# A change to a kernel

A Trainium2 kernel in raw Bass. Each change is traced through the code before it is run; then its result is given, and at the end why.

## The inputs

From the reference program:

~~~python
kernel_name = 'mk_prb_d1_jaxref_r8_3a9162'
~~~

The reference program's inputs, by name, type and shape:

~~~text
L0_attn_x: float32 [8, 512, 128]
L0_attn_norm_w: float32 [128]
L0_attn_in_proj_w: float32 [512, 128]
L0_attn_conv_w: float32 [256, 1, 4]
L0_attn_conv_b: float32 [256]
L0_attn_x_proj_w: float32 [40, 256]
L0_attn_dt_proj_w: float32 [256, 8]
L0_attn_dt_proj_b: float32 [256]
L0_attn_A_log: float32 [256, 16]
L0_attn_D_param: float32 [256]
L0_attn_out_proj_w: float32 [128, 256]
L0_ffn_w_router: float32 [8, 128]
L0_ffn_w_gate: float32 [8, 128, 352]
L0_ffn_w_up: float32 [8, 128, 352]
L0_ffn_w_down: float32 [8, 352, 128]
~~~

## The kernel

This version passes the check below. Parts that the changes do not touch are left out, as marked.

~~~python
import numpy as np
import concourse.bass as bass
from concourse import mybir
from contextlib import ExitStack
FP32 = mybir.dt.float32
ALU = mybir.AluOpType
ACT = mybir.ActivationFunctionType
AX = mybir.AxisListType
def build(nc, x, norm_w, w_in, conv_w, conv_b, x_proj, x_proj_r, dt_proj, dt_b, a_log, d_par, w_out,
          w_router, w_gate, w_up, w_down, ident, rank8, before, steps, x_slots, y_slots, out):
    P = 128
    NB, T, H = 8, 512, 128
    TT = T // P
    NT = NB * TT
    NH = 2
    C = NH * P
    S = 16
    K = conv_w.shape[0]
    R = dt_proj.shape[0]
    E, F = w_gate.shape[0], w_gate.shape[2]
    FC = [(f, min(128, F - f)) for f in range(0, F, 128)]
    NJ = 72
    assert NJ * P >= 2 * NT * P + E * (P - 1) and x_slots.shape[0] == NJ * P
    MB = NJ // (NB - 2)
    ND = 4
    NG = 4
    LN_EPS = 1e-5
    RMS_EPS = float(np.finfo(np.float32).eps)
    ST_LN, ST_RMS, ST_NORM, ST_TOP, ST_SEL, ST_SLOT, ST_TILE = 7, 15, 20, 33, 34, 55, 59
    ctx = ExitStack()
    with ctx:
        def sb(name, shape, dt=FP32):
            return ctx.enter_context(nc.sbuf_tensor(name, shape, dt))
        def sem(name):
            return ctx.enter_context(nc.semaphore(name))
# ... lines 36 to 39 left out
        wz_sb = sb("wz_sb", [P, C])
# ... lines 41 to 48 left out
        wo_sb = sb("wo_sb", [P, NH, H])
# ... lines 50 to 64 left out
        xhT = sb("xhT", [P, NB, T + K - 1])
# ... lines 66 to 94 left out
        u_sb = [sb(f"u_sb{i}", [P, NH, T]) for i in range(2)]
        zs_sb = sb("zs_sb", [P, NH, T])
        delta = [sb(f"delta{i}", [P, NH, T]) for i in range(2)]
        duT = [sb(f"duT{i}", [P, TT, C]) for i in range(2)]
        bc_sb = [sb(f"bc_sb{i}", [P, TT, 2 * S]) for i in range(2)]
        sp_m = sb("sp_m", [P, NH, T])
        sp_y = sb("sp_y", [P, NH, T])
        sp_l = sb("sp_l", [P, NH, T])
        sp_d = sb("sp_d", [P, NH, T])
        du = sp_d
# ... lines 105 to 114 left out
        bank = [ctx.enter_context(nc.psum_tensor(f"bank{i}", [P, 512], FP32)) for i in range(8)]
        DBU = bank[0:2]
        HT = [bank[2 + q][:, :].rearrange("p (a c) -> p a c", a=2) for q in range(2)]
        YB = bank[2:4]
        FB = bank[4:6]
        GB, UB = bank[6], bank[7]
        TB = (bank[0:2], bank[6:8])
        names = """in_small in_taps in_x0 in_x1 in_x2 in_x3 in_moe fill w_scaled ones xn_c rk_mm scat xs_in0 xs_in1 xt_mm xt_rdy th_rdy ga_rdy hid_rdy hq_mm hq_rdy dn_mm ys_rdy ys_out0 ys_out1 gat0 gat1 gat2 gat3 comb dbuT_a sp_corr a_ready stats_bn st rms_rt xn_w xh_w xn_pe xnT_a xnT_c xh_pe xhT_c
                   lgmm lg_c rt exp_rt rt_p x_pad acc_w g_mm u_mm
                   dbuT_p dbu_rdy da_rdy h_rdy ht_rdy y_acc
                   xc_mm u_rdy v_mm v_out bc_mm bc_rdy z_mm z_rdy sp_exp sp_ln
                   sp_pool sp_w wdt_mm wdt_rdy delta_rdy du_rdy dut_mm dut_rdy yb_mm g_sum g_rdy o_mm o_rdy o_out pool_go""".split()
        s = {k: sem(k) for k in names}
        BEGIN = {"o_mm": 1, "hid_rdy": 1, "hq_rdy": 1, "dn_mm": 1, "u_mm": 1, "ga_rdy": 1, "hq_mm": 1, "ys_rdy": 1,
                 "ys_out0": 16, "ys_out1": 16, "xh_pe": 2, "xn_pe": 2, "xnT_a": 2, "xhT_c": 2, "lgmm": 2 * TT}
        def begin(eng, *mine):
            for name in mine:
                eng.sem_inc(s[name], BEGIN[name])
        def wait(eng, name, val):
            val = val + BEGIN.get(name, 0)
            if isinstance(val, int) and val <= 0:
                return
            eng.wait_ge(s[name], val)
        MOE = [k for k in range(S) if k % 4 != 3]
        assert len(MOE) == MB and MB % 2 == 0
        def tile_of(b, k):
            return (b - 1) * MB + sum(m < k for m in MOE)
        def par_of(k):
            return sum(m < k for m in MOE) % 2
        def half_of(b, k):
            return (b - 1) * (MB // 2) + sum(m < k for m in MOE) // 2
        block = ctx.enter_context(nc.Block())
        x_v = x.rearrange("(n p) h -> p n h", p=P)
        out_v = out.rearrange("(n p) h -> p n h", p=P)
        SMALL = 16 * 15
        NX, XT = 4, NT // 4
        zblk = g_sb[:, 0, 0:P]
        @block.sync
        def _(sp):
            begin(sp, "ys_out0", "ys_out1")
            for i in range(NX):
                sp.dma_start(x_sb[:, i * XT:(i + 1) * XT, :], x_v[:, i * XT:(i + 1) * XT, :]).then_inc(s[f"in_x{i}"], 16)
            sp.wait_ge(s["ones"], 3)
            sp.wait_ge(s["in_small"], SMALL)
            sp.wait_ge(s[f"in_x{NX - 1}"], 16)
            sp.dma_start(x_slots.rearrange("(p a) h -> p (a h)", p=P).rearrange("p (r c) -> p r c", c=P),
                         zblk[:, :].unsqueeze(1).to_broadcast([P, NJ, P])).then_inc(s["fill"], 16)
            sp.dma_start(wg_sb[:, :, :], w_gate.rearrange("e h f -> h e f")).then_inc(s["in_moe"], 16)
            sp.dma_start(wu_sb[:, :, :], w_up.rearrange("e h f -> h e f")).then_inc(s["in_moe"], 16)
            for c, (f0, fn) in enumerate(FC):
                sp.dma_start(wd_sb[0:fn, :, c, :], w_down[:, f0:f0 + fn, :].rearrange("e f h -> f e h")).then_inc(s["in_moe"], 16)
            def load(j, q):
                wait(sp, "xt_mm", j - 1)
                sp.dma_start(xs[q][:, :], x_slots[bass.ds(j * P, P), :]).then_inc(s[f"xs_in{q}"], 16)
            def store(j, q):
                wait(sp, "ys_rdy", j + 1)
                sp.dma_start(y_slots[bass.ds(j * P, P), :], ys[q][:, :]).then_inc(s[f"ys_out{q}"], 16)
            sp.wait_ge(s["scat"], 16 * 2 * NT)
            load(0, 0)
            load(1, 1)
            store(0, 0)
            with sp.Fori(1, NJ // 2) as i:
                load(2 * i, 0)
                store(2 * i - 1, 1)
                load(2 * i + 1, 1)
                store(2 * i, 0)
            store(NJ - 1, 1)
            for b in range(NB):
                if b < NB - 1:
                    sp.wait_ge(s["comb"], 2 * TT * (b + 1))
                else:
                    sp.wait_ge(s["o_rdy"], NB)
                sp.dma_start(out_v[:, b * TT:(b + 1) * TT, :], acc[:, b * TT:(b + 1) * TT, :]).then_inc(s["o_out"], 16)
            sp.wait_ge(s["o_out"], 16 * NB)
        @block.scalar
        def _(act):
            begin(act, "hq_rdy", "ys_rdy", "xnT_a", "xhT_c")
            for dst, src in ((id_sb[:, :], ident), (rank_sb[:, :], rank8), (nw_sb[:, :], norm_w), (win_sb[:, :], w_in),
                             (cb_sb[:, :], conv_b), (dtb_sb[:, :], dt_b), (d_sb[:, :], d_par), (dtw_sb[:, :], dt_proj),
                             (wr_sb[:, :], w_router), (xp_sb[:, :, :], x_proj), (xr_sb[:, :], x_proj_r), (wo_sb[:, :, :], w_out),
                             (a_sb[:, :, :], a_log), (before_sb[:, :], before), (steps_sb[:, :], steps)):
                act.dma_start(dst, src).then_inc(s["in_small"], 16)
# ... lines 197 to 203 left out
            def turned(b, q):
                bn, bh = TB[q]
                wait(act, "xn_pe", b + 1)
                wait(act, "lgmm", TT * (b - 1))
                nc.scalar.activation(xnT_st[q], bn[:, :], ACT.Copy).then_inc(s["xnT_a"], 1)
                wait(act, "xh_pe", b + 1)
                nc.scalar.activation(xhT[:, bass.ds(b, 1), K - 1:], bh[:, :], ACT.Copy).then_inc(s["xhT_c"], 1)
            turned(0, 0)
            turned(1, 1)
            act.wait_ge(s["wdt_mm"], 1)
            nc.scalar.activation(wdt_sb[:, :, :].rearrange("p a c -> p (a c)"), bank[3][:, :], ACT.Copy).then_inc(s["wdt_rdy"], 1)
            with act.Fori(1, NB // 2) as j:
                turned(2 * j, 0)
# ... lines 217 to 219 left out
            def decay(b, q, k):
                n = b * S + k
                for hf in range(NH):
                    wait(act, "h_rdy", 2 * (n - ND) + hf + 1)
                    if k == 0 and hf == 0:
                        act.wait_ge(s["delta_rdy"], b + 1)
                    nc.scalar.activation(da[k % ND][:, hf, :], delta[q][:, hf, :], ACT.Exp,
                                         scale=a_sb[:, hf, k:k + 1]).then_inc(s["da_rdy"], 1)
            def scaled(b, q, k):
                wait(act, "dbu_rdy", 2 * (b * S + k - 1))
                if k == 0:
                    act.wait_ge(s["dut_rdy"], 2 * b + 2)
                for t in range(TT):
                    last = nc.scalar.activation(dbuT[k % 2][:, t, :], duT[q][:, t, :], ACT.Copy,
                                                scale=bc_sb[q][:, t, k:k + 1])
                last.then_inc(s["dbuT_a"], 1)
            def step(b, q, k, more, moe, edge):
                if k + 2 < S:
                    decay(b, q, k + 2)
                elif more:
                    decay(b + 1, 1 - q, k + 2 - S)
                if edge and k + 1 < S:
                    scaled(b, q, k + 1)
                if moe:
                    experts(b, k)
                if more:
                    front(b + 1, 1 - q, k)
                if k == 12:
                    z_gate(b)
            def z_gate(b):
                wait(act, "g_rdy", 2 * b)
                for hf in range(NH):
                    act.wait_ge(s["z_mm"], 2 * b + hf + 1)
                    nc.scalar.activation(zs_sb[:, hf, :], FB[hf][:, :], ACT.Silu).then_inc(s["z_rdy"], 1)
            def experts(b, k):
                j, here, prev = tile_of(b, k), k in MOE, k - 1 in MOE
                if prev:
                    wait(act, "hq_mm", j)
                    wait(act, "dn_mm", j - 1)
                    nc.scalar.activation(hidT[:, :, :].rearrange("p c t -> p (c t)"), GB[:, 0:len(FC) * P],
                                         ACT.Copy).then_inc(s["hq_rdy"], 1)
                if here:
                    act.wait_ge(s["xt_mm"], j + 1)
                    wait(act, "u_mm", j)
                    nc.scalar.activation(xT[:, :], UB[:, 0:P], ACT.Copy).then_inc(s["xt_rdy"], 1)
                if prev:
                    q = 1 - par_of(k) if here else par_of(k - 1)
                    wait(act, "dn_mm", j)
                    wait(act, f"ys_out{q}", 16 * half_of(b, k - 1))
                    nc.scalar.activation(ys[q][:, :], UB[:, 0:H], ACT.Copy).then_inc(s["ys_rdy"], 1)
                if here:
                    act.wait_ge(s["g_mm"], j + 1)
                    wait(act, "ga_rdy", j)
                    nc.scalar.activation(th[:, :], GB[:, 0:F], ACT.Tanh, scale=0.5).then_inc(s["th_rdy"], 1)
            def front(b, q, k):
                if k == 5:
                    wait(act, "g_sum", 2 * (b - 1))
                    wait(act, "du_rdy", b - 1)
                    for hf in range(NH):
                        act.wait_ge(s["xc_mm"], 2 * b + hf + 1)
                        nc.scalar.activation(u_sb[q][:, hf, :], FB[hf][:, :], ACT.Silu,
                                             bias=cb_sb[:, hf:hf + 1]).then_inc(s["u_rdy"], 1)
                if k in (7, 8):
                    hf = k - 7
                    if hf == 0:
                        wait(act, "delta_rdy", b)
                    act.wait_ge(s["v_mm"], 2 * b + hf + 1)
                    nc.scalar.activation(sp_m[:, hf, :], FB[hf][:, :], ACT.Relu, bias=dtb_sb[:, hf:hf + 1])
                    nc.scalar.activation(sp_y[:, hf, :], FB[hf][:, :], ACT.Abs,
                                         bias=dtb_sb[:, hf:hf + 1]).then_inc(s["v_out"], 1)
                    act.wait_ge(s["v_out"], 2 * b + hf + 1)
                    nc.scalar.activation(sp_y[:, hf, :], sp_y[:, hf, :], ACT.Exp, scale=-1.0).then_inc(s["sp_exp"], 1)
                if k == 9:
                    act.wait_ge(s["bc_mm"], b + 1)
                    nc.scalar.activation(bc_sb[q][:, :, :], FB[0][:, 0:TT * 2 * S].rearrange("p (t c) -> p t c", t=TT),
                                         ACT.Copy).then_inc(s["bc_rdy"], 1)
                if k == 10:
                    act.wait_ge(s["sp_w"], b + 1)
                    nc.scalar.activation(sp_l[:, :, :], sp_d[:, :, :], ACT.Ln).then_inc(s["sp_ln"], 1)
                if k == 14:
                    for i in range(2):
                        act.wait_ge(s["dut_mm"], 2 * b + i + 1)
                        nc.scalar.activation(duT[q][:, 2 * i:2 * i + 2, :], FB[1 - i][:, :].rearrange("p (a c) -> p a c", a=2),
                                             ACT.Copy).then_inc(s["dut_rdy"], 1)
            for k in range(S):
                front(0, 0, k)
            decay(0, 0, 0)
            decay(0, 0, 1)
            scaled(0, 0, 0)
            for k in range(S):
                step(0, 0, k, True, False, True)
            with act.Fori(0, (NB - 2) // 2) as j:
                for k in range(S):
# ... lines 313 to 319 left out
        def _(pool):
            with nc.allow_non_contiguous_dma(reason="taps over all partitions"):
                pool.dma_start(cw_sb[:, :, :].rearrange("p k c -> p (k c)"),
                               conv_w.rearrange("(a k) c -> a (k c)", a=1).to_broadcast([P, K * C])).then_inc(s["in_taps"], 16)
            nc.gpsimd.memset(xhT[:, :, 0:K - 1], 0.0).then_inc(s["x_pad"], 1)
            nc.gpsimd.memset(ones_sb[:, :], 1.0).then_inc(s["ones"], 1)
            nc.gpsimd.memset(zero_sb[:, :], 0.0).then_inc(s["ones"], 1)
            nc.gpsimd.memset(zblk, 0.0).then_inc(s["ones"], 1)
            pool.wait_ge(s["in_small"], SMALL)
            pool.wait_ge(s["in_taps"], 16)
            pool.wait_ge(s["a_ready"], 1)
            nc.gpsimd.tensor_scalar(a_sb[:, :, :], a_sb[:, :, :], -1.0, 1.0, ALU.mult, ALU.mult).then_inc(s["w_scaled"], 1)
            nc.gpsimd.tensor_scalar(wz_sb[:, :], win_sb[:, C:2 * C], nw_sb[:, 0:1], 1.0, ALU.mult, ALU.mult).then_inc(s["w_scaled"], 1)
            nc.gpsimd.tensor_scalar(wk_sb[:, 0, :], win_sb[:, 0:C], nw_sb[:, 0:1], 1.0, ALU.mult, ALU.mult).then_inc(s["w_scaled"], 1)
            pool.wait_ge(s["w_scaled"], 3)
            for k in range(K - 1, -1, -1):
                nc.gpsimd.tensor_tensor(wk_sb[:, k, :], wk_sb[:, 0, :], cw_sb[:, k, :], ALU.mult).then_inc(s["w_scaled"], 1)
            with pool.Fori(0, NB) as b:
                pool.wait_ge(s["xn_w"], b * TT + TT)
                nc.gpsimd.tensor_tensor(acc[:, bass.ds(b * TT, TT), :], x_sb[:, bass.ds(b * TT, TT), :],
                                        xn_all[:, bass.ds(b * TT, TT), :], ALU.add).then_inc(s["acc_w"], 1)
            def step(b, q, k, more, back, edge):
                n = b * S + k
                if not edge:
                    pool.wait_ge(s["dbu_rdy"], 2 * (n - 1))
                    if k == 0:
                        pool.wait_ge(s["dut_rdy"], 2 * b + 2)
                    pool.sem_inc(s["pool_go"], 1)
                    for t in range(TT):
                        last = nc.gpsimd.tensor_scalar(dbuT[k % 2][:, t, :], duT[q][:, t, :], bc_sb[q][:, t, k:k + 1], 1.0,
                                                       ALU.mult, ALU.mult)
                    last.then_inc(s["dbuT_p"], 1)
                if back and k == 2:
                    gate(b - 1, 1 - q)
                if more:
                    front(b + 1, 1 - q, k)
            def gate(b, q):
                for hf in range(NH):
                    pool.wait_ge(s["g_sum"], 2 * b + hf + 1)
                    if hf == 0:
                        pool.wait_ge(s["z_rdy"], 2 * b + 2)
                    nc.gpsimd.tensor_tensor(g_sb[:, hf, :], g_sb[:, hf, :], zs_sb[:, hf, :], ALU.mult).then_inc(s["g_rdy"], 1)
            def front(b, q, k):
                if k == 11:
                    pool.wait_ge(s["sp_corr"], b + 1)
                    nc.gpsimd.tensor_tensor(sp_m[:, :, :], sp_m[:, :, :], sp_y[:, :, :], ALU.subtract).then_inc(s["sp_pool"], 1)
                if k == 12:
                    pool.wait_ge(s["sp_pool"], b + 1)
                    pool.wait_ge(s["sp_ln"], b + 1)
                    wait(pool, "da_rdy", 2 * S * (b - 1))
                    nc.gpsimd.tensor_tensor(delta[q][:, :, :], sp_l[:, :, :], sp_m[:, :, :], ALU.add).then_inc(s["delta_rdy"], 1)
                    pool.wait_ge(s["delta_rdy"], b + 1)
                    nc.gpsimd.tensor_tensor(du[:, :, :], delta[q][:, :, :], u_sb[q][:, :, :], ALU.mult).then_inc(s["du_rdy"], 1)
            NSC = 8
            def scatter(n0, n1):
                for n in range(n0, n1):
                    for c in range(2):
                        nc.gpsimd.indirect_dma_start(x_slots, bass.IndirectOffsetOnAxis(ap=slot[:, c, n:n + 1], axis=0),
                                                     xn_all[:, n, :], None).then_inc(s["scat"], 16)
            def gather(n):
                wait(pool, "comb", 2 * (n - NG + 1))
                for c in range(2):
                    nc.gpsimd.indirect_dma_start(yg[:, n % NG, c, :], None, y_slots,
                                                 bass.IndirectOffsetOnAxis(ap=slot[:, c, n:n + 1], axis=0)).then_inc(s[f"gat{n % NG}"], 16)
            for k in range(S):
                front(0, 0, k)
            pool.wait_ge(s["st"], ST_SLOT)
            pool.wait_ge(s["fill"], 16)
            scatter(0, NSC)
            for k in range(S):
                step(0, 0, k, True, False, True)
                if k < 12:
                    scatter(NSC + k, NSC + k + 1)
            scatter(NSC + 12, NT)
            with pool.Fori(0, (NB - 2) // 2) as j:
                for k in range(S):
                    step(2 * j + 1, 1, k, True, True, False)
                for k in range(S):
                    step(2 * j + 2, 0, k, True, True, False)
            wait(pool, "ys_out0", 16 * NJ // 2)
            wait(pool, "ys_out1", 16 * NJ // 2)
            for k in range(S):
                step(NB - 1, 1, k, False, True, True)
                gather(2 * k)
                gather(2 * k + 1)
            gate(NB - 1, 1)
        @block.vector
        def _(dve):
            begin(dve, "hid_rdy", "ga_rdy")
            cnt = [0]
            def st(ins):
                cnt[0] += 1
                ins.then_inc(s["st"], 1)
                dve.wait_ge(s["st"], cnt[0])
# ... lines 414 to 420 left out
            def inverse_root(dst, roots):
                dve.wait_ge(s["rms_rt"], roots)
                st(nc.vector.reciprocal(dst[:, :], root[:, :]))
                st(nc.vector.tensor_tensor(a[:, :], dst[:, :], dst[:, :], ALU.mult))
                st(nc.vector.tensor_tensor(a[:, :], a[:, :], v1[:, :], ALU.mult))
                st(nc.vector.tensor_scalar(a[:, :], a[:, :], -0.5, 1.5, ALU.mult, ALU.add))
                st(nc.vector.tensor_tensor(dst[:, :], dst[:, :], a[:, :], ALU.mult))
# ... lines 428 to 441 left out
            def norm(b, q):
                for t in range(TT):
                    i = b * TT + t
                    nc.vector.tensor_scalar(xn_all[:, bass.ds(i, 1), :], x_sb[:, bass.ds(i, 1), :], mean[:, bass.ds(i, 1)],
                                            rstd[:, bass.ds(i, 1)], ALU.subtract, ALU.mult).then_inc(s["xn_w"], 1)
                wait(dve, "xh_pe", b - 1)
                for t in range(TT):
                    i = b * TT + t
                    dve.wait_ge(s["xn_w"], i + 1)
                    nc.vector.tensor_scalar(xh_st[q][:, t, :], xn_all[:, bass.ds(i, 1), :], rms[:, bass.ds(i, 1)], None,
                                            ALU.mult).then_inc(s["xh_w"], 1)
# ... lines 453 to 508 left out
            def scans(b, k):
                n = b * S + k
                for hf in range(NH):
                    dve.wait_ge(s["da_rdy"], 2 * n + hf + 1)
                    dve.wait_ge(s["dbu_rdy"], 2 * n + hf + 1)
                    if hf == 0:
                        wait(dve, "ht_rdy", 2 * (n - 1))
                    nc.vector.tensor_tensor_scan(h_sb[k % 2][:, hf, :], da[k % ND][:, hf, :], DBU[hf][:, :], 0.0,
                                                 ALU.mult, ALU.add).then_inc(s["h_rdy"], 1)
            def sums(b, q, k):
                n = b * S + k
                for t in range(TT):
                    if t % 2 == 0:
                        dve.wait_ge(s["ht_rdy"], 2 * n + t // 2 + 1)
                    ct = bc_sb[q][:, t, S + k:S + k + 1]
                    if k == 0:
                        if t == 0:
                            wait(dve, "yb_mm", 2 * b)
                        nc.vector.tensor_scalar(y_sb[:, t, :], HT[t // 2][:, t % 2, :], ct, None,
                                                ALU.mult).then_inc(s["y_acc"], 1)
                    else:
                        dve.wait_ge(s["y_acc"], TT * (n - 1) + t + 1)
                        nc.vector.scalar_tensor_tensor(y_sb[:, t, :], HT[t // 2][:, t % 2, :], ct, y_sb[:, t, :],
                                                       ALU.mult, ALU.add).then_inc(s["y_acc"], 1)
            def skip(b, q):
                wait(dve, "o_mm", b)
                for hf in range(NH):
                    dve.wait_ge(s["yb_mm"], 2 * b + hf + 1)
                    nc.vector.scalar_tensor_tensor(g_sb[:, hf, :], u_sb[q][:, hf, :], d_sb[:, hf:hf + 1], YB[hf][:, :],
                                                   ALU.mult, ALU.add).then_inc(s["g_sum"], 1)
            def store(b):
                wait(dve, "o_mm", b + 1)
                a_b = acc[:, bass.ds(b * TT, TT), :]
                nc.vector.tensor_tensor(a_b, GB[:, :].rearrange("p (t c) -> p t c", t=TT), a_b,
                                        ALU.add).then_inc(s["o_rdy"], 1)
            def experts(b, k):
                j = tile_of(b, k)
                dve.wait_ge(s["th_rdy"], j + 1)
                wait(dve, "hid_rdy", j)
                nc.vector.scalar_tensor_tensor(ga[:, :], th[:, :], 1.0, GB[:, 0:F], ALU.add, ALU.mult).then_inc(s["ga_rdy"], 1)
                wait(dve, "ga_rdy", j + 1)
                wait(dve, "u_mm", j + 1)
                wait(dve, "hq_mm", j)
                nc.vector.tensor_tensor(hid[:, :], ga[:, :], UB[:, 0:F], ALU.mult).then_inc(s["hid_rdy"], 1)
            def combine(n):
                dve.wait_ge(s[f"gat{n % NG}"], 32 * (n // NG + 1))
                if n < NT - TT:
                    dve.wait_ge(s["o_rdy"], n // TT + 1)
                for c, p in enumerate((p1, p2)):
                    if c:
                        dve.wait_ge(s["comb"], 2 * n + 1)
                    nc.vector.scalar_tensor_tensor(acc[:, n, :], yg[:, n % NG, c, :], p[:, n:n + 1], acc[:, n, :],
                                                   ALU.mult, ALU.add).then_inc(s["comb"], 1)
            def soft(b):
                dve.wait_ge(s["sp_exp"], 2 * b + 2)
                wait(dve, "dut_mm", 2 * b)
                nc.vector.tensor_scalar(sp_d[:, :, :], sp_y[:, :, :], 1.0, None, ALU.add).then_inc(s["sp_w"], 1)
                dve.wait_ge(s["sp_w"], b + 1)
                nc.vector.scalar_tensor_tensor(sp_y[:, :, :], sp_d[:, :, :], -1.0, sp_y[:, :, :], ALU.add,
                                               ALU.subtract).then_inc(s["sp_corr"], 1)
            def step(b, q, k, more, back, moe):
                scans(b, k)
                if back and k == 1:
                    skip(b - 1, 1 - q)
                if back and k == 4:
                    store(b - 1)
                if k > 0:
                    sums(b, q, k - 1)
                elif back:
                    sums(b - 1, 1 - q, S - 1)
                if moe and k in MOE:
                    experts(b, k)
                if more and k == 9:
                    soft(b + 1)
                if not more and k > 0:
                    combine(2 * k - 2)
                    combine(2 * k - 1)
            soft(0)
            for k in range(S):
                step(0, 0, k, True, False, False)
            with dve.Fori(0, (NB - 2) // 2) as j:
                for k in range(S):
                    step(2 * j + 1, 1, k, True, True, True)
                for k in range(S):
                    step(2 * j + 2, 0, k, True, True, True)
            for k in range(S):
                step(NB - 1, 1, k, False, True, False)
            sums(NB - 1, 1, S - 1)
            combine(NT - 2)
# ... lines 598 to 602 left out
        def _(pe):
            begin(pe, "o_mm", "dn_mm", "u_mm", "hq_mm", "xh_pe", "xn_pe", "lgmm")
            MM = nc.tensor.matmul
            pe.wait_ge(s["in_small"], SMALL)
            def turn(b, q):
# ... lines 608 to 621 left out
                for t in range(TT):
                    MM(bank[2][:, bass.ds((b * TT + t) * E, E)], xnT_st[q][:, t * P:(t + 1) * P], wr_sb[:, :],
                       start=True, stop=True).then_inc(s["lgmm"], 1)
            turn(0, 0)
            turn(1, 1)
            for hf in range(NH):
                last = MM(bank[3][:, hf * C:(hf + 1) * C], xr_sb[:, hf * P:(hf + 1) * P], dtw_sb[:, :], start=True, stop=True)
            last.then_inc(s["wdt_mm"], 1)
            for b in range(2, NB):
                turn(b, b % 2)
            def dbu_turn(b, k, edge):
                n = b * S + k
                if edge:
                    pe.wait_ge(s["dbuT_a"], n + 1 if b == 0 else n + 1 - (NB - 2) * S)
                else:
                    pe.wait_ge(s["dbuT_p"], n + 1 - S)
                for hf in range(NH):
                    wait(pe, "h_rdy", 2 * (n - 1) + hf + 1)
                    for t in range(TT):
                        last = nc.tensor.transpose(DBU[hf][:, t * P:(t + 1) * P], dbuT[k % 2][:, t, hf * P:(hf + 1) * P], id_sb[:, :])
                    last.then_inc(s["dbu_rdy"], 1)
            def h_turn(b, k):
                n = b * S + k
                pe.wait_ge(s["h_rdy"], 2 * n + 2)
                if k == 0:
                    wait(pe, "g_sum", 2 * b)
                for i in range(2):
                    wait(pe, "y_acc", TT * (n - 1) + 2 * i + 2)
                    for t in (2 * i, 2 * i + 1):
                        for hf in range(NH):
                            last = nc.tensor.transpose(HT[i][:, t % 2, hf * P:(hf + 1) * P], h_sb[k % 2][:, hf, t * P:(t + 1) * P], id_sb[:, :])
                    last.then_inc(s["ht_rdy"], 1)
            TAPS = {0: ((0, 0), (0, 1)), 1: ((0, 2),), 2: ((0, 3), (1, 0)), 3: ((1, 1),), 4: ((1, 2), (1, 3))}
            def front(b, q, k):
                for hf, tap in TAPS.get(k, ()):
                    if hf == 0 and tap == 0:
                        wait(pe, "dut_rdy", 2 * b)
                    last = MM(FB[hf][:, :], wk_sb[:, tap, hf * P:(hf + 1) * P], xhT[:, bass.ds(b, 1), tap:tap + T],
                              start=(tap == 0), stop=(tap == K - 1))
                    if tap == K - 1:
                        last.then_inc(s["xc_mm"], 1)
                if k in (6, 7):
                    hf = k - 6
                    if hf == 0:
                        pe.wait_ge(s["u_rdy"], 2 * b + 2)
                        pe.wait_ge(s["wdt_rdy"], 1)
                    for c in range(NH):
                        last = MM(FB[hf][:, :], wdt_sb[:, c, hf * P:(hf + 1) * P], u_sb[q][:, c, :], start=(c == 0), stop=(c == 1))
                    last.then_inc(s["v_mm"], 1)
                if k == 8:
                    pe.wait_ge(s["v_out"], 2 * b + 1)
                    for t in range(TT):
                        for hf in range(NH):
                            last = MM(FB[0][:, t * 2 * S:(t + 1) * 2 * S], u_sb[q][:, hf, t * P:(t + 1) * P], xp_sb[:, hf, R:],
                                      start=(hf == 0), stop=(hf == 1))
                    last.then_inc(s["bc_mm"], 1)
                if k == 13:
                    pe.wait_ge(s["du_rdy"], b + 1)
                    wait(pe, "z_rdy", 2 * b)
                    for i in range(2):
                        for t in (2 * i, 2 * i + 1):
                            for hf in range(NH):
                                last = nc.tensor.transpose(FB[1 - i][:, (t % 2) * C + hf * P:(t % 2) * C + (hf + 1) * P],
                                                           du[:, hf, t * P:(t + 1) * P], id_sb[:, :])
                        last.then_inc(s["dut_mm"], 1)
            def z_mm(b, more):
                if more:
                    pe.wait_ge(s["bc_rdy"], b + 2)
                    pe.wait_ge(s["v_out"], 2 * b + 4)
                for hf in range(NH):
                    MM(FB[hf][:, :], wz_sb[:, hf * P:(hf + 1) * P], xhT[:, bass.ds(b, 1), K - 1:], start=True,
                       stop=True).then_inc(s["z_mm"], 1)
            def y_turn(b):
                pe.wait_ge(s["y_acc"], TT * S * (b + 1))
                for hf in range(NH):
                    for t in range(TT):
                        last = nc.tensor.transpose(YB[hf][:, t * P:(t + 1) * P], y_sb[:, t, hf * P:(hf + 1) * P], id_sb[:, :])
                    last.then_inc(s["yb_mm"], 1)
            def project(b):
                pe.wait_ge(s["g_rdy"], 2 * b + 2)
                for t in range(TT):
                    for hf in range(NH):
                        last = MM(GB[:, t * H:(t + 1) * H], g_sb[:, hf, t * P:(t + 1) * P], wo_sb[:, hf, :],
                                  start=(hf == 0), stop=(hf == 1))
                last.then_inc(s["o_mm"], 1)
            def hidden_turn(j):
                wait(pe, "hid_rdy", j)
                for c, (f0, fn) in enumerate(FC):
                    last = nc.tensor.transpose(GB[0:fn, c * P:(c + 1) * P], hid[:, f0:f0 + fn], id_sb[:, :])
                last.then_inc(s["hq_mm"], 1)
            def slots_turn(b, k):
                j, q = tile_of(b, k), par_of(k)
                pe.wait_ge(s[f"xs_in{q}"], 16 * (half_of(b, k) + 1))
                wait(pe, "hid_rdy", j)
                if k - 1 not in MOE:
                    wait(pe, "ys_rdy", j)
                nc.tensor.transpose(UB[:, 0:P], xs[q][:, :], id_sb[:, :]).then_inc(s["xt_mm"], 1)
            def expert(j):
                return nc.tensor.value_load(texp[0:1, bass.ds(j, 1)], min_val=0, max_val=E - 1)
            def down(j, e, here):
                wait(pe, "hq_rdy", j)
                if here:
                    pe.wait_ge(s["xt_rdy"], j + 1)
                for c, (f0, fn) in enumerate(FC):
                    last = MM(UB[:, 0:H], hidT[0:fn, c, :], wd_sb[0:fn, bass.ds(e, 1), c, :], start=(c == 0),
                              stop=(c == len(FC) - 1))
                last.then_inc(s["dn_mm"], 1)
            def gate_up(j, e):
                pe.wait_ge(s["xt_rdy"], j + 1)
                wait(pe, "hq_rdy", j)
                MM(GB[:, 0:F], xT[:, :], wg_sb[:, bass.ds(e, 1), :], start=True, stop=True).then_inc(s["g_mm"], 1)
                wait(pe, "ys_rdy", j)
                MM(UB[:, 0:F], xT[:, :], wu_sb[:, bass.ds(e, 1), :], start=True, stop=True).then_inc(s["u_mm"], 1)
            def step(b, q, k, more, back, moe, edge):
                here, prev = moe and k in MOE, moe and k - 1 in MOE
                j = tile_of(b, k)
                dbu_turn(b, k, edge)
                if back and k == 1:
                    y_turn(b - 1)
                elif k > 0:
                    h_turn(b, k - 1)
                elif back:
                    h_turn(b - 1, S - 1)
                if prev:
                    hidden_turn(j)
                if here:
                    slots_turn(b, k)
                if more:
                    front(b + 1, 1 - q, k)
                if k == 11:
                    z_mm(b, more)
                if prev:
                    down(j, expert(j - 1), here)
                if back and k == 1:
                    h_turn(b, 0)
                if back and k == 3:
                    project(b - 1)
                if here:
                    if k == 4:
                        pe.wait_ge(s["o_rdy"], b)
                    gate_up(j, expert(j))
            pe.wait_ge(s["w_scaled"], 7)
            wait(pe, "xhT_c", NB)
            pe.wait_ge(s["x_pad"], 1)
            for k in range(S):
                front(0, 0, k)
                if k == 5:
                    pe.wait_ge(s["st"], ST_SEL)
                    pe.wait_ge(s["ones"], 1)
                    sel_v = sel[:, :, :].rearrange("p n e -> p (n e)")
                    MM(bank[2][:, 0:NT * E], before_sb[:, :], sel_v, start=True, stop=True).then_inc(s["rk_mm"], 1)
                    MM(bank[2][:, NT * E:2 * NT * E], ones_sb[:, :], sel_v, start=True, stop=True).then_inc(s["rk_mm"], 1)
            pe.wait_ge(s["st"], ST_TILE)
            for k in range(S):
# ... lines 776 to 787 left out
_IN = ["x", "norm_w", "w_in", "conv_w", "conv_b", "x_proj", "x_proj_r", "dt_proj", "dt_b", "a_log", "d_par", "w_out",
       "w_router", "w_gate", "w_up", "w_down", "ident", "rank8", "before", "steps"]
def kernel(L0_attn_x, L0_attn_norm_w, L0_attn_in_proj_w, L0_attn_conv_w, L0_attn_conv_b, L0_attn_x_proj_w,
# ... lines 791 to 794 left out
    def halves(a):
        a = np.asarray(a)
        return a.reshape(2, 128, -1).transpose(1, 0, 2)
    arrays = {
# ... lines 799 to 815 left out
        "rank8": np.tile(8.0 - np.arange(8, dtype=np.float32), (128, 1)),
        "before": np.triu(np.ones((128, 128), np.float32), 1),
        "steps": np.tile(np.concatenate([128 * np.arange(32), np.arange(72)]).astype(np.float32), (128, 1)),
# ... lines 819 to 821 left out
    for name in _IN:
        a = np.ascontiguousarray(arrays[name])
        sent[f"in_{name}"] = a
        args.append(nc.dram_tensor(f"in_{name}", a.shape, mybir.dt.from_np(a.dtype), kind="ExternalInput").ap())
    out = nc.dram_tensor("out", (4096, 128), FP32, kind="ExternalOutput").ap()
    x_slots = nc.dram_tensor("x_slots", (72 * 128, 128), FP32, kind="Internal").ap()
    y_slots = nc.dram_tensor("y_slots", (72 * 128, 128), FP32, kind="Internal").ap()
# ... lines 829 to 832 left out
~~~

## The check

Each version is built for the chip and then run in the instruction-level simulator with its race detector on. The run must end, and the outputs must be finite and agree with the reference within bounds. A version can fail by a data race, a semaphore race, a deadlock, NaN or inf, wrong values, a read of memory that it has not written, or a refusal by the build. The simulator fills memory that was never written with NaN and refuses most reads of bytes that still belong to an earlier tile.

## Change 1, to the kernel above

~~~diff
--- before.py
+++ after.py
@@ -123,7 +123,7 @@
                    lgmm lg_c rt exp_rt rt_p x_pad acc_w g_mm u_mm
                    dbuT_p dbu_rdy da_rdy h_rdy ht_rdy y_acc
                    xc_mm u_rdy v_mm v_out bc_mm bc_rdy z_mm z_rdy sp_exp sp_ln
-                   sp_pool sp_w wdt_mm wdt_rdy delta_rdy du_rdy dut_mm dut_rdy yb_mm g_sum g_rdy o_mm o_rdy o_out pool_go""".split()
+                   sp_rem sp_w z_th wdt_mm wdt_rdy delta_rdy du_rdy dut_mm dut_rdy yb_mm g_sum g_rdy o_mm o_rdy o_out pool_go""".split()
         s = {k: sem(k) for k in names}
         BEGIN = {"o_mm": 1, "hid_rdy": 1, "hq_rdy": 1, "dn_mm": 1, "u_mm": 1, "ga_rdy": 1, "hq_mm": 1, "ys_rdy": 1,
                  "ys_out0": 16, "ys_out1": 16, "xh_pe": 2, "xn_pe": 2, "xnT_a": 2, "xhT_c": 2, "lgmm": 2 * TT}
@@ -143,6 +143,7 @@
             return sum(m < k for m in MOE) % 2
         def half_of(b, k):
             return (b - 1) * (MB // 2) + sum(m < k for m in MOE) // 2
+        Z_STEP = {8: 1, 9: 0}
         block = ctx.enter_context(nc.Block())
         x_v = x.rearrange("(n p) h -> p n h", p=P)
         out_v = out.rearrange("(n p) h -> p n h", p=P)
@@ -186,6 +187,17 @@
                     sp.wait_ge(s["o_rdy"], NB)
                 sp.dma_start(out_v[:, b * TT:(b + 1) * TT, :], acc[:, b * TT:(b + 1) * TT, :]).then_inc(s["o_out"], 16)
             sp.wait_ge(s["o_out"], 16 * NB)
+        def remainder(eng, ops, b):
+            eng.wait_ge(s["sp_corr"], b + 1)
+            ops.tensor_tensor(sp_m[:, :, :], sp_m[:, :, :], sp_y[:, :, :], ALU.subtract).then_inc(s["sp_rem"], 1)
+        def softplus(eng, ops, b, q):
+            eng.wait_ge(s["sp_rem"], b + 1)
+            eng.wait_ge(s["sp_ln"], b + 1)
+            wait(eng, "da_rdy", 2 * S * (b - 1))
+            ops.tensor_tensor(delta[q][:, :, :], sp_l[:, :, :], sp_m[:, :, :], ALU.add).then_inc(s["delta_rdy"], 1)
+        def input_scale(eng, ops, b, q):
+            eng.wait_ge(s["delta_rdy"], b + 1)
+            ops.tensor_tensor(du[:, :, :], delta[q][:, :, :], u_sb[q][:, :, :], ALU.mult).then_inc(s["du_rdy"], 1)
         @block.scalar
         def _(act):
             begin(act, "hq_rdy", "ys_rdy", "xnT_a", "xhT_c")
@@ -234,23 +246,26 @@
                                                 scale=bc_sb[q][:, t, k:k + 1])
                 last.then_inc(s["dbuT_a"], 1)
             def step(b, q, k, more, moe, edge):
+                if moe and k % 4 == 0:
+                    experts(b, k)
                 if k + 2 < S:
                     decay(b, q, k + 2)
                 elif more:
                     decay(b + 1, 1 - q, k + 2 - S)
                 if edge and k + 1 < S:
                     scaled(b, q, k + 1)
-                if moe:
+                if moe and k % 4 != 0:
                     experts(b, k)
                 if more:
                     front(b + 1, 1 - q, k)
-                if k == 12:
-                    z_gate(b)
-            def z_gate(b):
-                wait(act, "g_rdy", 2 * b)
-                for hf in range(NH):
-                    act.wait_ge(s["z_mm"], 2 * b + hf + 1)
-                    nc.scalar.activation(zs_sb[:, hf, :], FB[hf][:, :], ACT.Silu).then_inc(s["z_rdy"], 1)
+                if k in Z_STEP:
+                    z_gate(b, k)
+            def z_gate(b, k):
+                i, hf = k - 8, Z_STEP[k]
+                if i == 0:
+                    wait(act, "g_rdy", 2 * b)
+                act.wait_ge(s["z_mm"], 2 * b + i + 1)
+                nc.scalar.activation(zs_sb[:, hf, :], FB[hf][:, :], ACT.Tanh, scale=0.5).then_inc(s["z_th"], 1)
             def experts(b, k):
                 j, here, prev = tile_of(b, k), k in MOE, k - 1 in MOE
                 if prev:
@@ -272,15 +287,15 @@
                     wait(act, "ga_rdy", j)
                     nc.scalar.activation(th[:, :], GB[:, 0:F], ACT.Tanh, scale=0.5).then_inc(s["th_rdy"], 1)
             def front(b, q, k):
-                if k == 5:
+                if k == 3:
                     wait(act, "g_sum", 2 * (b - 1))
                     wait(act, "du_rdy", b - 1)
                     for hf in range(NH):
                         act.wait_ge(s["xc_mm"], 2 * b + hf + 1)
                         nc.scalar.activation(u_sb[q][:, hf, :], FB[hf][:, :], ACT.Silu,
                                              bias=cb_sb[:, hf:hf + 1]).then_inc(s["u_rdy"], 1)
-                if k in (7, 8):
-                    hf = k - 7
+                if k in (5, 6):
+                    hf = k - 5
                     if hf == 0:
                         wait(act, "delta_rdy", b)
                     act.wait_ge(s["v_mm"], 2 * b + hf + 1)
@@ -289,14 +304,14 @@
                                          bias=dtb_sb[:, hf:hf + 1]).then_inc(s["v_out"], 1)
                     act.wait_ge(s["v_out"], 2 * b + hf + 1)
                     nc.scalar.activation(sp_y[:, hf, :], sp_y[:, hf, :], ACT.Exp, scale=-1.0).then_inc(s["sp_exp"], 1)
-                if k == 9:
+                if k == 7:
+                    act.wait_ge(s["sp_w"], b + 1)
+                    nc.scalar.activation(sp_l[:, :, :], sp_d[:, :, :], ACT.Ln).then_inc(s["sp_ln"], 1)
+                if k == 8:
                     act.wait_ge(s["bc_mm"], b + 1)
                     nc.scalar.activation(bc_sb[q][:, :, :], FB[0][:, 0:TT * 2 * S].rearrange("p (t c) -> p t c", t=TT),
                                          ACT.Copy).then_inc(s["bc_rdy"], 1)
-                if k == 10:
-                    act.wait_ge(s["sp_w"], b + 1)
-                    nc.scalar.activation(sp_l[:, :, :], sp_d[:, :, :], ACT.Ln).then_inc(s["sp_ln"], 1)
-                if k == 14:
+                if k == 13:
                     for i in range(2):
                         act.wait_ge(s["dut_mm"], 2 * b + i + 1)
                         nc.scalar.activation(duT[q][:, 2 * i:2 * i + 2, :], FB[1 - i][:, :].rearrange("p (a c) -> p a c", a=2),
@@ -330,8 +345,9 @@
             pool.wait_ge(s["a_ready"], 1)
             nc.gpsimd.tensor_scalar(a_sb[:, :, :], a_sb[:, :, :], -1.0, 1.0, ALU.mult, ALU.mult).then_inc(s["w_scaled"], 1)
             nc.gpsimd.tensor_scalar(wz_sb[:, :], win_sb[:, C:2 * C], nw_sb[:, 0:1], 1.0, ALU.mult, ALU.mult).then_inc(s["w_scaled"], 1)
+            nc.gpsimd.tensor_scalar(wo_sb[:, :, :], wo_sb[:, :, :], 0.5, 1.0, ALU.mult, ALU.mult).then_inc(s["w_scaled"], 1)
             nc.gpsimd.tensor_scalar(wk_sb[:, 0, :], win_sb[:, 0:C], nw_sb[:, 0:1], 1.0, ALU.mult, ALU.mult).then_inc(s["w_scaled"], 1)
-            pool.wait_ge(s["w_scaled"], 3)
+            pool.wait_ge(s["w_scaled"], 4)
             for k in range(K - 1, -1, -1):
                 nc.gpsimd.tensor_tensor(wk_sb[:, k, :], wk_sb[:, 0, :], cw_sb[:, k, :], ALU.mult).then_inc(s["w_scaled"], 1)
             with pool.Fori(0, NB) as b:
@@ -360,17 +376,12 @@
                         pool.wait_ge(s["z_rdy"], 2 * b + 2)
                     nc.gpsimd.tensor_tensor(g_sb[:, hf, :], g_sb[:, hf, :], zs_sb[:, hf, :], ALU.mult).then_inc(s["g_rdy"], 1)
             def front(b, q, k):
+                if k == 9:
+                    remainder(pool, nc.gpsimd, b)
+                if k == 10:
+                    softplus(pool, nc.gpsimd, b, q)
                 if k == 11:
-                    pool.wait_ge(s["sp_corr"], b + 1)
-                    nc.gpsimd.tensor_tensor(sp_m[:, :, :], sp_m[:, :, :], sp_y[:, :, :], ALU.subtract).then_inc(s["sp_pool"], 1)
-                if k == 12:
-                    pool.wait_ge(s["sp_pool"], b + 1)
-                    pool.wait_ge(s["sp_ln"], b + 1)
-                    wait(pool, "da_rdy", 2 * S * (b - 1))
-                    nc.gpsimd.tensor_tensor(delta[q][:, :, :], sp_l[:, :, :], sp_m[:, :, :], ALU.add).then_inc(s["delta_rdy"], 1)
-                    pool.wait_ge(s["delta_rdy"], b + 1)
-                    nc.gpsimd.tensor_tensor(du[:, :, :], delta[q][:, :, :], u_sb[q][:, :, :], ALU.mult).then_inc(s["du_rdy"], 1)
-            NSC = 8
+                    input_scale(pool, nc.gpsimd, b, q)
             def scatter(n0, n1):
                 for n in range(n0, n1):
                     for c in range(2):
@@ -381,16 +392,9 @@
                 for c in range(2):
                     nc.gpsimd.indirect_dma_start(yg[:, n % NG, c, :], None, y_slots,
                                                  bass.IndirectOffsetOnAxis(ap=slot[:, c, n:n + 1], axis=0)).then_inc(s[f"gat{n % NG}"], 16)
-            for k in range(S):
-                front(0, 0, k)
             pool.wait_ge(s["st"], ST_SLOT)
             pool.wait_ge(s["fill"], 16)
-            scatter(0, NSC)
-            for k in range(S):
-                step(0, 0, k, True, False, True)
-                if k < 12:
-                    scatter(NSC + k, NSC + k + 1)
-            scatter(NSC + 12, NT)
+            scatter(0, NT)
             with pool.Fori(0, (NB - 2) // 2) as j:
                 for k in range(S):
                     step(2 * j + 1, 1, k, True, True, False)
@@ -578,12 +582,29 @@
                     sums(b - 1, 1 - q, S - 1)
                 if moe and k in MOE:
                     experts(b, k)
-                if more and k == 9:
+                if more and k == 7:
                     soft(b + 1)
+                if k in Z_STEP:
+                    z_gate(b, k)
+                if isinstance(b, int) and b == 0:
+                    if k == 9:
+                        remainder(dve, nc.vector, 1)
+                    if k == 10:
+                        softplus(dve, nc.vector, 1, 1)
+                    if k == 11:
+                        input_scale(dve, nc.vector, 1, 1)
                 if not more and k > 0:
                     combine(2 * k - 2)
                     combine(2 * k - 1)
+            def z_gate(b, k):
+                i, hf = k - 8, Z_STEP[k]
+                dve.wait_ge(s["z_th"], 2 * b + i + 1)
+                nc.vector.scalar_tensor_tensor(zs_sb[:, hf, :], zs_sb[:, hf, :], 1.0, FB[hf][:, :], ALU.add,
+                                               ALU.mult).then_inc(s["z_rdy"], 1)
             soft(0)
+            remainder(dve, nc.vector, 0)
+            softplus(dve, nc.vector, 0, 0)
+            input_scale(dve, nc.vector, 0, 0)
             for k in range(S):
                 step(0, 0, k, True, False, False)
             with dve.Fori(0, (NB - 2) // 2) as j:
@@ -651,7 +672,7 @@
                         for hf in range(NH):
                             last = nc.tensor.transpose(HT[i][:, t % 2, hf * P:(hf + 1) * P], h_sb[k % 2][:, hf, t * P:(t + 1) * P], id_sb[:, :])
                     last.then_inc(s["ht_rdy"], 1)
-            TAPS = {0: ((0, 0), (0, 1)), 1: ((0, 2),), 2: ((0, 3), (1, 0)), 3: ((1, 1),), 4: ((1, 2), (1, 3))}
+            TAPS = {0: ((0, 0), (0, 1), (0, 2)), 1: ((0, 3), (1, 0)), 2: ((1, 1), (1, 2), (1, 3))}
             def front(b, q, k):
                 for hf, tap in TAPS.get(k, ()):
                     if hf == 0 and tap == 0:
@@ -660,22 +681,22 @@
                               start=(tap == 0), stop=(tap == K - 1))
                     if tap == K - 1:
                         last.then_inc(s["xc_mm"], 1)
-                if k in (6, 7):
-                    hf = k - 6
+                if k in (4, 5):
+                    hf = k - 4
                     if hf == 0:
                         pe.wait_ge(s["u_rdy"], 2 * b + 2)
                         pe.wait_ge(s["wdt_rdy"], 1)
                     for c in range(NH):
                         last = MM(FB[hf][:, :], wdt_sb[:, c, hf * P:(hf + 1) * P], u_sb[q][:, c, :], start=(c == 0), stop=(c == 1))
                     last.then_inc(s["v_mm"], 1)
-                if k == 8:
+                if k == 7:
                     pe.wait_ge(s["v_out"], 2 * b + 1)
                     for t in range(TT):
                         for hf in range(NH):
                             last = MM(FB[0][:, t * 2 * S:(t + 1) * 2 * S], u_sb[q][:, hf, t * P:(t + 1) * P], xp_sb[:, hf, R:],
                                       start=(hf == 0), stop=(hf == 1))
                     last.then_inc(s["bc_mm"], 1)
-                if k == 13:
+                if k == 12:
                     pe.wait_ge(s["du_rdy"], b + 1)
                     wait(pe, "z_rdy", 2 * b)
                     for i in range(2):
@@ -684,13 +705,15 @@
                                 last = nc.tensor.transpose(FB[1 - i][:, (t % 2) * C + hf * P:(t % 2) * C + (hf + 1) * P],
                                                            du[:, hf, t * P:(t + 1) * P], id_sb[:, :])
                         last.then_inc(s["dut_mm"], 1)
-            def z_mm(b, more):
+            def z_mm(b, k, more):
+                hf = Z_STEP[k + 1]
                 if more:
-                    pe.wait_ge(s["bc_rdy"], b + 2)
-                    pe.wait_ge(s["v_out"], 2 * b + 4)
-                for hf in range(NH):
-                    MM(FB[hf][:, :], wz_sb[:, hf * P:(hf + 1) * P], xhT[:, bass.ds(b, 1), K - 1:], start=True,
-                       stop=True).then_inc(s["z_mm"], 1)
+                    if hf:
+                        pe.wait_ge(s["v_out"], 2 * b + 4)
+                    else:
+                        pe.wait_ge(s["bc_rdy"], b + 2)
+                MM(FB[hf][:, :], wz_sb[:, hf * P:(hf + 1) * P], xhT[:, bass.ds(b, 1), K - 1:], start=True,
+                   stop=True).then_inc(s["z_mm"], 1)
             def y_turn(b):
                 pe.wait_ge(s["y_acc"], TT * S * (b + 1))
                 for hf in range(NH):
@@ -746,11 +769,13 @@
                     hidden_turn(j)
                 if here:
                     slots_turn(b, k)
-                if more:
+                if prev and not here:
+                    down(j, expert(j - 1), here)
+                if more and k != 4:
                     front(b + 1, 1 - q, k)
-                if k == 11:
-                    z_mm(b, more)
-                if prev:
+                if k + 1 in Z_STEP:
+                    z_mm(b, k, more)
+                if prev and here:
                     down(j, expert(j - 1), here)
                 if back and k == 1:
                     h_turn(b, 0)
@@ -760,7 +785,9 @@
                     if k == 4:
                         pe.wait_ge(s["o_rdy"], b)
                     gate_up(j, expert(j))
-            pe.wait_ge(s["w_scaled"], 7)
+                if more and k == 4:
+                    front(b + 1, 1 - q, k)
+            pe.wait_ge(s["w_scaled"], 8)
             wait(pe, "xhT_c", NB)
             pe.wait_ge(s["x_pad"], 1)
             for k in range(S):
~~~

### Trace

1. The hunks, in order.
 - Names: `sp_pool` becomes `sp_rem`, and `z_th` is new.
 - `Z_STEP = {8: 1, 9: 0}` is new.
 - `remainder`, `softplus` and `input_scale` become helpers taking an engine (`sp_m`, `sp_y`, `sp_l`, `delta`, `du`; `sp_rem`, `sp_ln`, `delta_rdy`, `du_rdy`).
 - ACT `step`: `experts` moves ahead of `decay` when `k % 4 == 0`. `z_gate` handles one half at k=8 and one at k=9, as Tanh into `zs_sb` with `z_th`.
 - ACT `front`: u at 3, v at 5 and 6, Ln at 7, `bc_sb` at 8, `duT` at 13.
 - Pool: `wo_sb` is scaled by 0.5 and the `w_scaled` wait becomes 4. The softplus work sits at 9, 10, 11. The pool prologue and its batch-0 steps go; all scatters are issued together.
 - DVE: `soft` at 7, a new `z_gate`, and softplus work for batches 0 and 1.
 - PE: new `TAPS`, v at 4 and 5, bc at 7, dut at 12, z halves at 7 and 8, `down` split by `here`, front(4) after `gate_up`, and `w_scaled` wait 8.

2. Does the `w_scaled` count fit? Pool increments for `a_sb`, `wz_sb`, `wo_sb`, `wk_sb[:, 0]`, which is 4, and then K times. `K - 1` is tap 3 in `TAPS`, so K=4 and the total is 8. PE waits for 8 before any `project`, and `wo_sb` itself was loaded under `in_small`, which pool waits for. Both counts agree.

3. Is the gate value kept? `zs_sb` holds tanh(z/2), then `(zs + 1.0) * FB[hf]`, which is 2·z·sigmoid(z). The halved `wo_sb` cancels the factor 2 in `project`. The operands are one SBUF tensor and one PSUM tensor, so the Trainium skill's PSUM-page limit of one PSUM tensor input per VectorE instruction is met. The value is right.

4. Do the new FB readers race with PE?
 - z half 1 goes into FB[1] at PE step 7, after `v_out` reaches 2b+4, which covers both v reads of batch b+1.
 - ACT reads FB[1] and posts `z_th`; DVE reads it only after `z_th >= 2b+1`, then posts `z_rdy`.
 - The next writer is the du transpose at k=12, called as `front(b+1, ...)`, whose `wait(pe, "z_rdy", 2 * b)` is 2b+2 in terms of the current batch.
 - Half 0 into FB[0] waits for `bc_rdy >= b+2`, so the bc copy is out first.
 
 ACT's rewrite of `zs_sb` waits for `g_rdy >= 2b`, so pool has read the last values. The bank accesses are ordered.

5. Does the prologue move forward? PE front(0) posts `xc_mm`, ACT gives `u_rdy`, PE gives v, and ACT posts `sp_exp` to 2. DVE `soft(0)` posts `sp_w` and `sp_corr`. ACT Ln at k=7 posts `sp_ln`=1, and DVE then runs `remainder`, `softplus` and `input_scale`, giving `sp_rem`=1, `delta_rdy`=1, `du_rdy`=1. PE front(0, 12) needs `du_rdy`=1 and no `z_rdy`. PE's bc at k=7 feeds ACT at k=8. Nothing closes a loop. `du` aliases `sp_d`, and its write follows `delta_rdy`, which follows `sp_ln`, so Ln has already read it.

6. Do two engines raising `sp_rem`, `delta_rdy` and `du_rdy` meet one wait? DVE raises values 1 and 2. Pool starts at batch 2, after `sp_corr >= 3`, which DVE posts in `soft(2)`, later in its stream. DVE's `input_scale` for batch 1 is behind `delta_rdy >= 2`, and pool's third `delta_rdy` comes after `sp_rem` 3. `soft(2)` also waits for `dut_mm` 4, which follows `du_rdy` 2. The increments are ordered.

7. Does batch 0 clear z? PE step 8 of b=0 has no expert work. `z_mm(0, 8, True)` picks `Z_STEP[9]`=0 and waits for `bc_rdy >= 2`. ACT step 8 of b=0 runs `decay`, `scaled(9)`, then `front(1, 1, 8)`. Its `bc_mm >= 2` came from PE step 7, and it posts `bc_rdy`=2. PE goes on.

8. Does the same step clear at b=1, the first expert batch? The ACT and PE loop calls are partly left out. The DVE loop is printed with `moe` True and waits for `th_rdy`, which only ACT `experts` raises, after `g_mm`, which only PE `gate_up` raises. So experts run on both engines.
 
 MOE omits only k with `k % 4 == 3`, so k=8 is in MOE and k-1=7 is not: `here` is true, `prev` false. With MB = 72/6 = 12, `tile_of(1, 8)` is 6 (members 0, 1, 2, 4, 5, 6).

9. ACT stream at step (1, 8). `if moe and k % 4 == 0: experts(b, k)` comes first. It waits for `xt_mm >= 7`, copies `xT`, posts `xt_rdy`, and then executes `act.wait_ge(s["g_mm"], j + 1)`, so `g_mm >= 7`. Only after this come `decay(10)` and `front(2, 0, 8)`, which contains the copy posting `bc_rdy` to 3.

10. PE stream at step (1, 8). The order is `dbu_turn`, `h_turn(7)`, `slots_turn` (posting `xt_mm`=7), and a front(2, 0, 8) that now does nothing. Then `if k + 1 in Z_STEP: z_mm(b, k, more)` runs with hf=0 and `more` true: `pe.wait_ge(s["bc_rdy"], b + 2)`, so `bc_rdy >= 3`. `gate_up(6, ...)`, which would raise `g_mm` to 7, is below it in the same step.

11. Can either wait be met by another increment? `bc_rdy` has one increment per ACT front at k=8: front(0) gives 1, front(1) gives 2, and front(2) gives 3, the one stuck behind `experts(1, 8)`. `g_mm` has one increment per `gate_up`; tiles 0 to 5 give 6. Neither name is in BEGIN. ACT waits for PE's `gate_up(6)`, and PE waits for ACT's front(2, 8). Each engine runs its waits in its own stream order, so neither passes. Leaving `experts` after `decay` would not alter this, because `front` follows it in both positions.

12. Do the other reordered steps show the same? At k=4 front is placed after `gate_up`, so PE does not wait for ACT's later work there. At k=12 PE waits for `du_rdy` from pool step 11, which needs ACT's Ln at 7, already issued before `experts(12)`, and for `z_rdy` from DVE step 9. At k=7 neither `here` nor `prev` holds, because 7 is outside MOE while 6 is inside it, so `prev` is in fact true.

13. Step 12's reading of k=7 is corrected: `here` is false and `prev` is true. `down` for tile 5 comes before front and needs `hq_rdy` from ACT `experts(7)`, which precedes ACT's front(7). `z_mm` half 1 needs `v_out` from ACT step 6. No loop closes at 7.

14. The forecast is a hang in the first expert batch, at step 8: ACT held on `g_mm >= 7` and PE on `bc_rdy >= 3`, on every schedule. The accesses traced before that point are ordered, so no earlier fault is expected to be met. The left-out loop arguments that decide this are already forced by the DVE loop's waits.

Verdict before the run: it deadlocks (chance of passing: 3 in 100).

### Result

The version failed with a data race.

~~~text
PsumBankConflict: PSUM bank conflict (core 0): PE WRITE(bank4) and the earlier Activation READ(bank4) both use PSUM bank 4, partitions 0-31, and nothing orders them: the earlier instruction is Activation instruction #46 and engine PE is only synchronized with Activation instructions through #45.
Prior Instruction I-242 : ACT Activation wait:S[bc_mm]>=1 out=[dt.float32@bc_sb0_set:[[128, 128], [1, 128]]] in=[dt.float32@bank4_set:[[512, 128], [1, 128]], 0, 1, 0] func=ActivationFunctionType.Copy  update:S[bc_rdy]++1
Current Instruction I-5065 :  PE Matmult out=[dt.float32@bank4_set:[[512, 128], [1, 128]]] in=[dt.float32@id_sb_set:[[128, 128], [1, 128]], dt.float32@sp_d_set+256:[[1024, 128], [1, 128]]] start_tensor_calc=True stop_tensor_calc=True is_transpose=True tile_size=(128, 128) tile_position=(0, 0) 
~~~

## Trying a fix

PE's transpose into bank4 reads `sp_d_set+256`, so it is `front(0, 0, 12)` at i=1, t=2, writing `FB[0]`. Activation instruction #46 is the copy of `FB[0]` into `bc_sb0`. PE knows Activation only through #45, the Ln at k=7. Before the change Ln followed the copy, so `du_rdy` covered it; moving Ln from k=10 to 7, ahead of the copy at 8, broke that. Batch 0 has no earlier `z_mm` wait for `bc_rdy`. The transposes need `bc_rdy >= b + 1`, placed where the bank is reused, keeping the new order. Steps 9 to 11 also hold: the hang at step (1, 8) lies behind this race. `z_mm` waits for `bc_rdy` above `gate_up`, so it has to follow `gate_up`.

~~~diff
--- before.py
+++ after.py
@@ -699,4 +699,5 @@
                 if k == 12:
                     pe.wait_ge(s["du_rdy"], b + 1)
+                    pe.wait_ge(s["bc_rdy"], b + 1)
                     wait(pe, "z_rdy", 2 * b)
                     for i in range(2):
@@ -774,6 +775,4 @@
                 if more and k != 4:
                     front(b + 1, 1 - q, k)
-                if k + 1 in Z_STEP:
-                    z_mm(b, k, more)
                 if prev and here:
                     down(j, expert(j - 1), here)
@@ -786,4 +785,6 @@
                         pe.wait_ge(s["o_rdy"], b)
                     gate_up(j, expert(j))
+                if k + 1 in Z_STEP:
+                    z_mm(b, k, more)
                 if more and k == 4:
                     front(b + 1, 1 - q, k)
~~~

ACT posts the awaited `bc_rdy` at k=8, before its `dut_mm` wait at 13, so the new wait orders the bank and closes no loop. At step 8 `gate_up` now releases ACT's `experts`, then the copy releases `z_mm`; ACT's own z wait there needs only the half from PE step 7. No count changes. The remaining risk is a later race or hang in the shifted steps or left-out lines, which the early stop hid. Chance of passing: 85 in 100.

The patched version passed the check.

The run met neither the race nor a hang; the patched version was not run on a chip. No run tested either hunk alone, so the hang at step (1, 8) was never seen, only traced. That trace also rests on the ACT and PE loop calls, which are partly left out and are inferred from DVE's printed ones. The patch cures the race with a real edge in batch 0; in later batches `z_mm` has already waited for that count. At step 8 it gives up issuing the z matmul ahead of `gate_up`.

## Why change 1 failed

The rule: accesses by two engines to one PSUM bank in the same 32-partition quadrant need an ordering chain, as the PSUM page of the Trainium skill asks. Before the change, ACT copied at k=9 and ran Ln at k=10, so `du_rdy` implied the copy.

The second fault's rule: a wait may not stand above the increment that its own signaller awaits before it signals.

On a chip nothing orders the pair, and the skill page says a collision raises an error and can spoil reads. The copy directly follows Ln while DVE still does two full ops, so it would likely finish first; not run.

The trace in hindsight. Step 5 stopped short. It noted "PE front(0, 12) needs `du_rdy`=1 and no `z_rdy`", then asked whether a loop closes and whether Ln had read `sp_d`, never who still reads `FB[0]`. Step 4 cleared the du transposes through `z_rdy` and `bc_rdy`, assuming that a `z_mm` runs before them; the prologue's `front(0, 0, k)` has none, so its closing "The bank accesses are ordered" is false. Step 14's "accesses traced before that point are ordered" is therefore false.

Steps 8 to 11 hold on recount. The race stopped the run in the prologue, before that hang could show.

To carry over. When instructions on one engine swap places, list each wait elsewhere that relied on the later one to imply the earlier one. Check every PSUM bank's next writer in the prologue separately, where waits found in the loop's other steps are absent.
